# Selective state-space blocks with top-2 routed mixture-of-experts layers

A Trainium2 kernel in raw Bass, and a series of changes to it. Each change is traced through the code, then its result is given.

The kernel keeps the activations of 4096 tokens in the SBUF buffer `X` and runs phases for routing, expert matmuls, combining and the `mamba` block, each in its own `nc.Block()`. In `mamba` the tokens go in `MCH` = 8 chunks of 512: a front part produces the scan inputs of chunk k + 1 while the scan of chunk k and the back part of an earlier chunk run, interleaved by the slots of `ITEMS`. The tensor engine writes two front and two back PSUM banks in turn, counted by `f_w` and `k_w`, and the readers count evacuations in `f_r` and `k_r`. Routing and combining move rows with indirect DMAs issued from GPSIMD, with one `sent` or `landed` semaphore per buffer and choice. Inside a block the order between engines comes from explicit semaphore waits, most of them with targets computed from the chunk or loop index.

## The inputs

The reference program's inputs, by name, type and shape:

~~~text
L0_attn_x: float32 [2, 2048, 256]
L0_attn_in_proj_w: float32 [1024, 256]
L0_attn_conv_w: float32 [512, 4]
L0_attn_conv_b: float32 [512]
L0_attn_x_proj_w: float32 [96, 512]
L0_attn_dt_proj_w: float32 [512, 64]
L0_attn_dt_proj_b: float32 [512]
L0_attn_A_log: float32 [512, 16]
L0_attn_D: float32 [512]
L0_attn_out_proj_w: float32 [256, 512]
L0_attn_c_fc_w: float32 [512, 256]
L0_attn_c_proj_w: float32 [256, 512]
L0_ffn_gate_w: float32 [8, 256]
L0_ffn_gate_b: float32 [8]
L0_ffn_W1: float32 [8, 256, 1024]
L0_ffn_b1: float32 [8, 1024]
L0_ffn_W2: float32 [8, 1024, 256]
L0_ffn_b2: float32 [8, 256]
~~~

## The kernel

This version passes the check below. Parts that the changes do not touch are left out, as marked.

~~~python
import concourse.bass as bass
from concourse import mybir
from contextlib import ExitStack
FP32 = mybir.dt.float32
FP32R = mybir.dt.float32r
BF16 = mybir.dt.bfloat16
U32 = mybir.dt.uint32
ALU = mybir.AluOpType
ACT = mybir.ActivationFunctionType
AX = mybir.AxisListType
P = 128
TOKENS, D = 4096, 256
BATCH = 2
TT = TOKENS // P
DK = D // P
EXPERTS, FF, TOPK = 8, 1024, 2
CAP = 640
ROWS_E = TOPK * CAP
ROWS = EXPERTS * ROWS_E
CH = 256
CPE = ROWS_E // CH
CHT = CH // P
NCHUNK = EXPERTS * CPE
FK = FF // P
FP = FK // 2
DROPPED = 20000
LN_EPS = 1e-5
RMS_EPS = 1.1920928955078125e-07
DI, DS, DC, DR = 512, 16, 4, 64
EK = DI // P
CT = 512
CTT = CT // P
MCH = TOKENS // CT
XPR = DR + 2 * DS
W_IN, W_XP = 0, DK * 2 * DI
W_DT = W_XP + EK * XPR
W_OUT = W_DT + DI
W_FC = W_OUT + EK * D
W_PJ = W_FC + DK * 2 * D
W_ALL = W_PJ + EK * D
C_CW, C_CB, C_DB, C_D, C_AL, C_ALL = 0, 4, 5, 6, 7, 7 + DS
def sem_maker(nc, C, tag):
    def get(name, own=False):
        full = f"{tag}_{name}" if own else f"{tag[0]}_{name}"
        if full not in C["sems"]:
            C["sems"][full] = C["whole"].enter_context(nc.semaphore(full))
        return C["sems"][full]
    return get
def buf_maker(nc, ctx, tag):
    return lambda name, shape, dt=FP32: ctx.enter_context(nc.sbuf_tensor(f"{tag}_{name}", shape, dt))
def chain(eng, sem):
    count = [0]
    def link(instruction):
        count[0] += 1
        instruction.then_inc(sem, 1)
        eng.wait_ge(sem, count[0])
    return link
def route(nc, tag, X, C, PS, R, xrows, x_dram, zero_rows):
    ctx = ExitStack()
    with ctx:
# ... lines 61 to 76 left out
        zcol = sb("zcol", [P, TT])
        base = sb("base", [P, TOPK, EXPERTS])
        slot = sb("slot", [P, TOPK, TT])
        xs = sb("xs", [P, 4, D])
        ixs = sb("ixs", [P, 4, TOPK], U32)
        zrow = sb("zrow", [P, 2048])
        x_in = [sem(f"x_in{q}") for q in range(4)]
        zero_set, zeroed = sem("zero_set"), sem("zeroed")
        dch, var_ok, rstd_ok = sem("dch"), sem("var_ok"), sem("rstd_ok")
        xn_ok, tp_ok, xnT_ok, lgp_ok, lg_ok = sem("xn_ok"), sem("tp_ok"), sem("xnT_ok"), sem("lgp_ok"), sem("lg_ok")
        sh_ok, ex_ok, ohb_ok, cum_ok = sem("sh_ok"), sem("ex_ok"), sem("ohb_ok"), sem("cum_ok")
        xs_ok, turned = sem("xs_ok"), sem("turned")
        sent = [[sem(f"sent{b}_{c}", own=True) for c in range(TOPK)] for b in range(4)]
        block = ctx.enter_context(nc.Block())
        Q = TT // 4
        @block.sync
        def _(sp):
            if x_dram is not None:
                for q in range(4):
                    sp.dma_start(X[:, q * Q:(q + 1) * Q, :],
                                 x_dram[q * Q * P:(q + 1) * Q * P, :].rearrange("(t p) d -> p t d", p=P)).then_inc(x_in[q], 16)
            if zero_rows:
                sp.wait_ge(zero_set, 1)
                rows = 8 * P
                for r in range(ROWS // rows):
                    sp.dma_start(xrows[r * rows:(r + 1) * rows, :].rearrange("(p a) d -> p (a d)", p=P),
                                 zrow[:, :]).then_inc(zeroed, 16)
        @block.vector
        def _(dve):
            V = nc.vector
# ... lines 107 to 118 left out
            V.tensor_tensor(dif, st[:, :, 1], st[:, :, 4], ALU.subtract)
            link(V.tensor_tensor(rstd, st[:, :, 2], st[:, :, 5], ALU.add))
            link(V.tensor_scalar(mean, mean, 0.5, None, ALU.mult))
            link(V.tensor_tensor(dif, dif, dif, ALU.mult))
            link(V.tensor_scalar(dif, dif, 0.25, LN_EPS, ALU.mult, ALU.add))
            V.scalar_tensor_tensor(rstd, rstd, 1.0 / D, dif, ALU.mult, ALU.add).then_inc(var_ok, 1)
            dve.wait_ge(rstd_ok, 1)
            def normed(out, t):
                return V.tensor_scalar(out, X[:, bass.ds(t, 1), :].rearrange("p o d -> p (o d)"),
                                       mean[:, bass.ds(t, 1)], rstd[:, bass.ds(t, 1)], ALU.subtract, ALU.mult)
            with dve.Fori(0, TT // 8, 1) as i:
                for g in range(2):
                    if g == 0:
                        pass
                    for a in range(4):
                        last = normed(xn[:, g, a, :], i * 8 + (g * 4 + a))
                    last.then_inc(xn_ok, 1)
                for g in range(2):
                    dve.wait_ge(lgp_ok, i * 2 + (g + 1))
                    V.tensor_tensor(lg[:, bass.ds(i * 8 + g * 4, 4), :],
                                    PS[:, 4 + g, 0:4 * EXPERTS].rearrange("p (t e) -> p t e", e=EXPERTS),
                                    C["gb"][:, :].unsqueeze(1).to_broadcast([P, 4, EXPERTS]), ALU.add).then_inc(lg_ok, 1)
            dve.wait_ge(lg_ok, TT // 4)
            bc = lambda a: a.unsqueeze(2).to_broadcast([P, TT, EXPERTS])
            link(V.tensor_reduce(red[:, 0, :], lg[:, :, :], AX.X, ALU.max))
            V.tensor_tensor(lg[:, :, :], lg[:, :, :], bc(red[:, 0, :]), ALU.subtract).then_inc(sh_ok, 1)
# ... lines 145 to 180 left out
            link(V.scalar_tensor_tensor(R["w"][:, :, :], R["w"][:, :, :], 0.5, red[:, 2:4, :], ALU.mult, ALU.mult))
            def fill(i, first=False):
                for b in range(4):
                    if not first:
                        for c in range(TOPK):
                            dve.wait_ge(sent[b][c], i * 16)
                    normed(xs[:, b, :], i * 4 + b)
                    V.tensor_copy(ixs[:, b, :], R["idx"][:, :, bass.ds(i * 4 + b, 1)].rearrange("p c o -> p (c o)")).then_inc(xs_ok, 1)
# ... lines 189 to 192 left out
        def _(gp):
            G = nc.gpsimd
            gp.wait_ge(var_ok, 1)
            G.tensor_tensor(rstd, rstd, mhalf, ALU.pow).then_inc(rstd_ok, 1)
            bound = gp.to_reg(ROWS - 1)
            if zero_rows:
                gp.wait_ge(zeroed, 16 * (ROWS // (8 * P)))
            with gp.Fori(0, TT // 4, 1) as i:
                for b in range(4):
                    gp.wait_ge(xs_ok, i * 4 + (b + 1))
                    gp.sem_inc(turned, 1)
                    for c in range(TOPK):
                        G.indirect_dma_start(out=xrows, out_offset=bass.IndirectOffsetOnAxis(ap=ixs[:, b, c:c + 1], axis=0),
                                             in_=xs[:, b, :], in_offset=None, bounds_check=bound,
                                             oob_is_err=False).then_inc(sent[b][c], 16)
            for b in range(4):
                for c in range(TOPK):
                    gp.wait_ge(sent[b][c], 16 * (TT // 4))
        @block.scalar
        def _(act):
            with act.Fori(0, TT // 8, 1) as i:
                for g in range(2):
                    act.wait_ge(tp_ok, i * 2 + (g + 1))
                    nc.scalar.activation(xnT[:, g, :, :], PS[:, 2 * g:2 * g + 2, :], ACT.Copy).then_inc(xnT_ok, 1)
            act.wait_ge(sh_ok, 1)
            nc.scalar.activation(lg[:, :, :], lg[:, :, :], ACT.Exp).then_inc(ex_ok, 1)
        @block.tensor
        def _(pe):
            with pe.Fori(0, TT // 8, 1) as i:
                for g in range(2):
                    pe.wait_ge(xn_ok, i * 2 + (g + 1))
                    for k in range(DK):
                        for a in range(4):
                            last = nc.tensor.transpose(PS[:, 2 * g + k, a * P:(a + 1) * P], xn[:, g, a, k * P:(k + 1) * P],
                                                       C["ident"][:, :])
                    last.then_inc(tp_ok, 1)
                for g in range(2):
                    pe.wait_ge(xnT_ok, i * 2 + (g + 1))
                    for a in range(4):
                        for k in range(DK):
                            last = nc.tensor.matmul(PS[:, 4 + g, a * EXPERTS:(a + 1) * EXPERTS],
                                                    xnT[:, g, k, a * P:(a + 1) * P], C["gate"][:, k, :],
                                                    start=(k == 0), stop=(k == DK - 1))
                    last.then_inc(lgp_ok, 1)
            pe.wait_ge(lg_ok, TT // 4)
            pe.wait_ge(ohb_ok, 1)
            ohf = ohb[:, :, :, :].rearrange("p c t e -> p (c t e)")
            nc.tensor.matmul(PS[:, 0, :], C["upper"][:, :], ohf, start=True, stop=True)
            nc.tensor.matmul(PS[:, 1, :], C["onesb"][:, :], ohf, start=True, stop=True).then_inc(cum_ok, 1)
def experts(nc, tag, C, PS, xrows, yrows, W1, W2, b2):
    ctx = ExitStack()
    with ctx:
# ... lines 245 to 251 left out
        u = sb("u", [P, FP, 2, CH])
        hh = sb("hh", [P, 2, FK, CH], FP32R)
        hl = sb("hl", [P, 2, FK, CH], FP32R)
        ysb = sb("ysb", [P, 2, CHT, D])
        b2_all = sb("b2", [P, EXPERTS, D])
        b2_in = sem("b2_in")
        wraw = [sem(f"wraw{q}") for q in range(4)]
        wh_ok, wl_ok = sem("wh_ok"), sem("wl_ok")
        xin_ok = [sem(f"xin{b}") for b in range(2)]
        xT_ok, xh_ok, xl_ok = sem("xT_ok"), sem("xh_ok"), sem("xl_ok")
        s1_ok, u_ok, hh_ok, hl_ok = sem("s1_ok"), sem("u_ok"), sem("hh_ok"), sem("hl_ok")
        y_ok, yb_ok = sem("y_ok"), sem("yb_ok")
        stored, ysb_free = [sem(f"stored{b}", own=True) for b in range(2)], sem("ysb_free")
        block = ctx.enter_context(nc.Block())
        B_XT, B_S1, B_Y = 0, 1, 5
        TURN = 2 * CPE
        Y0, YB0, YF0 = 1, 2, 2
        def chunks(eng, step):
            with eng.Fori(0, EXPERTS // 2 - 1, 1) as i:
                for c in range(TURN):
                    step(i, c, False)
            for c in range(TURN):
                step(EXPERTS // 2 - 1, c, True)
        @block.sync
        def _(sp):
            def load_x(i, c):
                sp.dma_start(xin[:, c % 2, :, :],
                             xrows[bass.ds(i * (TURN * CH) + c * CH, CH), :].rearrange("(t p) d -> p t d", p=P)).then_inc(xin_ok[c % 2], 16)
            def load_w(e, q):
                if q < 2:
                    src = W1[bass.ds(e, 1), q * P:(q + 1) * P, :].rearrange("o p f -> p (o f)")
                    sp.dma_start(raw[:, q, :], src).then_inc(wraw[q], 16)
                else:
                    src = W2[bass.ds(e, 1), (q - 2) * 4 * P:(q - 1) * 4 * P, :].rearrange("o (j p) d -> p (o j) d", p=P)
                    sp.dma_start(raw[:, q, :].rearrange("p (j d) -> p j d", d=D), src).then_inc(wraw[q], 16)
            load_x(0, 0)
            load_x(0, 1)
            for q in range(4):
                load_w(0, q)
            sp.dma_start(b2_all[:, :, :].rearrange("p e d -> p (e d)"), b2.to_broadcast([P, EXPERTS * D])).then_inc(b2_in, 16)
            def step(i, c, last):
                e2, j = divmod(c, CPE)
                if j < 4 and not (last and e2 == 1):
                    sp.wait_ge(wl_ok, i * 8 + (4 * e2 + j + 1))
                    load_w(i * 2 + (e2 + 1), j)
                if not (last and c + 2 >= TURN):
                    sp.wait_ge(xT_ok, i * TURN + (c + 1))
                    load_x(i, c + 2)
            chunks(sp, step)
        @block.gpsimd
        def _(gp):
            def step(i, c, last):
                gp.wait_ge(yb_ok, i * TURN + (c + 1 + YB0))
                gp.dma_start(yrows[bass.ds(i * (TURN * CH) + c * CH, CH), :].rearrange("(t p) d -> p t d", p=P),
                             ysb[:, c % 2, :, :]).then_inc(stored[c % 2], 16)
                gp.wait_ge(stored[c % 2], i * (16 * CPE) + 16 * (c // 2 + 1))
                gp.sem_inc(ysb_free, 1)
            chunks(gp, step)
        @block.tensor
        def _(pe):
            M = nc.tensor.matmul
            pe.sem_inc(y_ok, Y0)
            def turn(i, c, first=False):
                pe.wait_ge(xin_ok[c % 2], i * (16 * CPE) + 16 * (c // 2 + 1))
                if not first:
# ... lines 317 to 321 left out
                last.then_inc(xT_ok, 1)
            def up(i, c, first=False):
                e2, j = divmod(c, CPE)
                w = e2 % 2
# ... lines 326 to 363 left out
        def _(act):
            A = nc.scalar.activation
# ... lines 366 to 392 left out
        def _(dve):
            V = nc.vector
# ... lines 395 to 403 left out
            def hidden(i, c):
# ... lines 405 to 410 left out
                def low(pair):
                    dve.wait_ge(hh_ok, i * (TURN * FP) + (c * FP + pair + 1))
                    V.scalar_tensor_tensor(hl[:, c % 2, 2 * pair:2 * pair + 2, :], u[:, pair, :, :], 0.0,
                                           hh[:, c % 2, 2 * pair:2 * pair + 2, :].bitcast(FP32), ALU.max, ALU.subtract).then_inc(hl_ok, 1)
                bias(0)
                for pair in range(1, FP):
# ... lines 417 to 419 left out
            def out(i, c):
                e2 = c // CPE
                dve.wait_ge(y_ok, i * TURN + (c + 1 + Y0))
                dve.wait_ge(ysb_free, i * TURN + (c - 1 + YF0))
                b2 = b2_all[:, bass.ds(i * 2 + e2, 1), :].rearrange("p o d -> p (o d)")
                V.tensor_tensor(ysb[:, c % 2, :, :], PS[:, B_Y + c % 2, :].rearrange("p (t d) -> p t d", t=CHT),
# ... lines 426 to 440 left out
                out(i, c)
                if j >= 1 and not (last and e2 == 1):
                    split_w(*((1, i) if e2 == 0 else (0, i + 1)), j - 1)
            chunks(dve, step)
def combine(nc, tag, C, X, R, yrows, out_dram):
    ctx = ExitStack()
    with ctx:
        sem, sb = sem_maker(nc, C, tag), buf_maker(nc, ctx, tag)
        NB = 8
        got = sb("got", [P, NB, TOPK, D])
        ix = sb("ix", [P, NB, TOPK], U32)
        cleared, ix_ok, added, done, turned = sem("cleared"), sem("ix_ok"), sem("added"), sem("done"), sem("turned")
        landed = [[sem(f"landed{b}_{c}", own=True) for c in range(TOPK)] for b in range(NB)]
        block = ctx.enter_context(nc.Block())
        @block.gpsimd
        def _(gp):
            G = nc.gpsimd
            G.memset(got[:, :, :, :], 0.0).then_inc(cleared, 1)
            gp.wait_ge(cleared, 1)
            bound = gp.to_reg(ROWS - 1)
            with gp.Fori(0, TT // NB, 1) as i:
                for b in range(NB):
                    gp.wait_ge(added, i * NB + (b + 1))
                    G.tensor_copy(ix[:, b, :], R["idx"][:, :, bass.ds(i * NB + b, 1)].rearrange("p c o -> p (c o)")).then_inc(ix_ok, 1)
                    gp.wait_ge(ix_ok, i * NB + (b + 1))
                    gp.sem_inc(turned, 1)
                    for c in range(TOPK):
                        G.indirect_dma_start(out=got[:, b, c, :], out_offset=None, in_=yrows,
                                             in_offset=bass.IndirectOffsetOnAxis(ap=ix[:, b, c:c + 1], axis=0),
                                             bounds_check=bound, oob_is_err=False).then_inc(landed[b][c], 16)
        @block.vector
        def _(dve):
            V = nc.vector
            dve.sem_inc(added, NB)
            with dve.Fori(0, TT // NB, 1) as i:
                for b in range(NB):
                    x = X[:, bass.ds(i * NB + b, 1), :].rearrange("p o d -> p (o d)")
                    for c in range(TOPK):
                        dve.wait_ge(landed[b][c], i * 16 + 16)
                        w = R["w"][:, c, bass.ds(i * NB + b, 1)]
                        last = V.scalar_tensor_tensor(x, got[:, b, c, :], w, x, ALU.mult, ALU.add)
                        if c == 0:
                            last.then_inc(done, 1)
                            dve.wait_ge(done, i * NB + (b + 1))
                    last.then_inc(added, 1)
        if out_dram is not None:
            @block.sync
            def _(sp):
                stored = sem("stored")
                Q = TT // 4
                for q in range(4):
                    sp.wait_ge(added, NB + (q + 1) * Q)
                    sp.dma_start(out_dram[q * Q * P:(q + 1) * Q * P, :].rearrange("(t p) d -> p t d", p=P),
                                 X[:, q * Q:(q + 1) * Q, :]).then_inc(stored, 16)
                sp.wait_ge(stored, 64)
def mamba(nc, X, C, PS, mamba_w, mamba_c, bc_dram):
    ctx = ExitStack()
    with ctx:
        sem, sb = sem_maker(nc, C, "m"), buf_maker(nc, ctx, "m")
        MW = sb("MW", [P, W_ALL])
        mc = sb("mc", [P, EK, C_ALL])
        A = sb("A", [P, EK, DS])
# ... lines 503 to 508 left out
        XI = sb("XI", [P, EK, DC - 1 + CT])
        U = sb("U", [P, EK, CT])
# ... lines 511 to 513 left out
        XR = sb("XR", [P, CTT, D])
        XP = sb("XP", [P, CTT, D])
        ssq = sb("ssq", [P, CTT])
        SZ = sb("SZ", [P, 2, EK, CT])
        DT = sb("DT", [P, 2, EK, CT])
        DTU = sb("DTU", [P, 2, EK, CT])
        dA = sb("dA", [P, EK, CT])
        dB = sb("dB", [P, EK, CT])
        H = sb("H", [P, EK, CT])
        G = sb("G", [P, EK, CT])
        ST = sb("ST", [P, DS, EK])
        NBC = 2
        BC = sb("BC", [P, NBC, 2, CT])
        sp1 = sb("sp1", [P, 2, CT])
        XD = sb("XD", [P, CT])
        w_in, c_in, dch, a_raw, a_ok, diag_ok = (sem(n) for n in ("w_in", "c_in", "dch", "a_raw", "a_ok", "diag_ok"))
        var_ok, rstd_ok, ms_ok, rrms_ok = (sem(n) for n in ("var_ok", "rstd_ok", "ms_ok", "rrms_ok"))
        f_w, f_r = sem("f_w"), sem("f_r")
        k_w, k_r = sem("k_w"), sem("k_r")
        xr_ok, tail_ok, u_ok, sz_ok = sem("xr_ok"), sem("tail_ok"), sem("u_ok"), sem("sz_ok")
        sp_abs, sp_exp, sp_ln, dt_ok, dtu_ok = (sem(n) for n in ("sp_abs", "sp_exp", "sp_ln", "dt_ok", "dtu_ok"))
        bc_out = sem("bc_out")
        bc_in = [sem(f"bc_in{b}") for b in range(NBC)]
        dA_ok, dB_ok, scanned, g_ok, g_read, kept = (sem(n) for n in ("dA_ok", "dB_ok", "scanned", "g_ok", "g_read", "kept"))
        yz_ok, xn_ok, sq_ok, v_ok, rs_ok, hr_ok, q_ok, xa_ok = (sem(n) for n in (
            "yz_ok", "xn_ok", "sq_ok", "v_ok", "rs_ok", "hr_ok", "q_ok", "xa_ok"))
        block = ctx.enter_context(nc.Block())
        B_F, B_K, B_Y = 0, 2, 4
        F_USE = {use: n for n, use in enumerate(
            [("T", 0), ("T", 1), ("x", 0), ("x", 1), ("x", 2), ("x", 3), ("z", 0), ("z", 1), ("conv", 0), ("conv", 1),
             ("conv", 2), ("conv", 3), ("z", 2), ("z", 3), ("xp", 0), ("dt", 0), ("dt", 1), ("dt", 2), ("dt", 3)])}
        K_USE = {use: n for n, use in enumerate(
            [("out", 0), ("out", 1), ("T", 0), ("T", 1), ("fc", 0), ("fc", 1), ("fc", 2), ("fc", 3), ("pj", 0), ("pj", 1)])}
        NF, NK = len(F_USE), len(K_USE)
        KR0 = 2
        ITEMS = {
            0: ["F_xr", "F_T"], 1: ["F_x01"], 2: ["F_x23"], 3: ["K_out"], 4: ["F_z01", "K_sq"], 5: ["F_c0", "K_v"],
            6: ["F_c1", "K_hr"], 7: ["K_T", "F_c2"], 8: ["F_c3"], 9: ["F_z23", "F_silu"], 10: ["K_fc01"], 11: ["K_fc23"],
            12: ["F_xp"], 13: ["F_dt"], 14: ["K_pj"],
        }
        FRONT = [p for s in sorted(ITEMS) for p in ITEMS[s] if p[0] == "F"]
        BACK = [p for s in sorted(ITEMS) for p in ITEMS[s] if p[0] == "K"]
        def run(eng, turn, front, back):
            for p in FRONT:
                front(p, 0, 0)
            turn(0, 0, True, False)
            with eng.Fori(0, MCH // 2 - 1, 1) as i:
                turn(i * 2 + 1, 1, True, True)
                turn(i * 2 + 2, 0, True, True)
            turn(MCH - 1, 1, False, True)
            for p in ["K_yz"] + BACK:
# ... lines 565 to 571 left out
        def is_first(k):
            return isinstance(k, int) and k == 0
        def f_bank(use, rows=P):
            return PS[0:rows, B_F + F_USE[use] % 2, :]
        def k_bank(use):
            return PS[:, B_K + K_USE[use] % 2, :]
        def weights(at, width, tile, lo, n):
            return MW[:, at + tile * width + lo:at + tile * width + lo + n]
        @block.sync
        def _(sp):
            sp.dma_start(mc[:, :, :], mamba_c).then_inc(c_in, 16)
            sp.dma_start(MW[:, :], mamba_w).then_inc(w_in, 16)
            def load(k, s):
                src = bc_dram[bass.ds(k, 1), :, s:s + 1, :].rearrange("o j q t -> (o q) j t")
                sp.dma_start(BC[:, s % NBC, :, :], src.to_broadcast([P, 2, CT])).then_inc(bc_in[s % NBC], 16)
            def front(p, k, par):
                if p == "F_xp":
                    sp.wait_ge(f_r, k * NF + (F_USE["xp", 0] + 1))
                    sp.dma_start(bc_dram[bass.ds(k, 1), :, :, :].rearrange("o j s t -> (o j s) t"),
                                 XD[DR:XPR, :]).then_inc(bc_out, 16)
            def back(p, k, par):
                pass
            def turn(k, par, has_front, has_back):
                sp.wait_ge(bc_out, k * 16 + 16)
                for s in range(DS):
                    if s >= NBC or not is_first(k):
                        sp.wait_ge(g_ok, k * (2 * DS) + 2 * (s - NBC + 1))
                    load(k, s)
                    if s == 14 and has_front:
                        front("F_xp", k + 1, 1 - par)
            run(sp, turn, front, back)
        @block.tensor
        def _(pe):
            M = nc.tensor.matmul
            pe.sem_inc(k_r, KR0)
            pe.wait_ge(w_in, 16)
            pe.wait_ge(diag_ok, 1)
            def front(p, k, par):
                def bank_free(use):
                    if not (is_first(k) and F_USE[use] < 2):
                        pe.wait_ge(f_r, k * NF + (F_USE[use] - 1))
                if p == "F_T":
                    pe.wait_ge(xr_ok, k + 1)
                    for d in range(DK):
                        bank_free(("T", d))
                        for t in range(CTT):
                            last = nc.tensor.transpose(f_bank(("T", d))[:, t * P:(t + 1) * P], XR[:, t, d * P:(d + 1) * P], C["ident"][:, :])
                        last.then_inc(f_w, 1)
                elif p[:3] in ("F_x", "F_z") and p[3:] in ("01", "23"):
                    for n in (int(p[3]), int(p[4])):
                        use = (p[2], n)
                        pe.wait_ge(f_r, k * NF + 2)
                        bank_free(use)
                        for d in range(DK):
                            last = M(f_bank(use), weights(W_IN, 2 * DI, d, (0 if p[2] == "x" else DI) + n * P, P), xrT[:, d, :],
                                     start=(d == 0), stop=(d == DK - 1))
                        last.then_inc(f_w, 1)
                elif p[:3] == "F_c":
                    use = ("conv", int(p[3]))
                    pe.wait_ge(f_r, k * NF + (F_USE["x", 3] + 1))
                    bank_free(use)
                    for tap in range(DC):
                        last = M(f_bank(use), taps[:, use[1], tap, :], XI[:, use[1], tap:tap + CT], start=(tap == 0), stop=(tap == DC - 1))
                    last.then_inc(f_w, 1)
                elif p == "F_xp":
                    use = ("xp", 0)
                    pe.wait_ge(u_ok, k + 1)
                    bank_free(use)
                    for e in range(EK):
                        last = M(f_bank(use, XPR), weights(W_XP, XPR, e, 0, XPR), U[:, e, :], start=(e == 0), stop=(e == EK - 1))
                    last.then_inc(f_w, 1)
                elif p == "F_dt":
                    pe.wait_ge(f_r, k * NF + (F_USE["xp", 0] + 1))
                    for n in range(EK):
                        bank_free(("dt", n))
                        M(f_bank(("dt", n)), MW[0:DR, W_DT + n * P:W_DT + (n + 1) * P], XD[0:DR, :], start=True, stop=True).then_inc(f_w, 1)
            def back(p, k, par):
                def bank_free(use):
                    pe.wait_ge(k_r, k * NK + (K_USE[use] - 1 + KR0))
                if p in ("K_out", "K_pj"):
                    kind, at = ("out", W_OUT) if p == "K_out" else ("pj", W_PJ)
                    pe.wait_ge(*((yz_ok, k * 2 + 2) if p == "K_out" else (q_ok, k * 2 + 2)))
                    for a in range(2):
                        bank_free((kind, a))
# ... lines 656 to 660 left out
                elif p == "K_T":
                    pe.wait_ge(hr_ok, k + 1)
                    for d in range(DK):
                        bank_free(("T", d))
# ... lines 665 to 667 left out
                elif p[:4] == "K_fc":
                    pe.wait_ge(k_r, k * NK + (K_USE["T", 1] + 1 + KR0))
                    for n in (int(p[4]), int(p[5])):
                        bank_free(("fc", n))
# ... lines 672 to 689 left out
        def _(act):
            def F(out, in_, func, **kw):
                return nc.scalar.activation(out, in_, func, **kw)
# ... lines 693 to 695 left out
            exp_set()
            F(A[:, :, :], mc[:, :, C_AL:C_AL + DS], ACT.Exp).then_inc(a_raw, 1)
            act.wait_ge(a_ok, 1)
            def evac(use, k, out, **kw):
                act.wait_ge(f_w, k * NF + (F_USE[use] + 1))
                F(out, f_bank(use), kw.pop("func", ACT.Copy), **kw).then_inc(f_r, 1)
            def front(p, k, par):
                if p == "F_T":
                    for d in range(DK):
                        evac(("T", d), k, xrT[:, d, :])
                elif p in ("F_x01", "F_x23"):
                    act.wait_ge(tail_ok, k + 1)
                    for n in (int(p[3]), int(p[4])):
                        evac(("x", n), k, XI[:, n, DC - 1:])
                elif p in ("F_z01", "F_z23"):
                    if not (isinstance(k, int) and k < 2):
                        act.wait_ge(yz_ok, k * 2 - 2)
                    for n in (int(p[3]), int(p[4])):
                        evac(("z", n), k, SZ[:, par, n, :])
                elif p[:3] == "F_c":
                    if not is_first(k):
                        act.wait_ge(dtu_ok, k * 2)
                    n = int(p[3])
                    evac(("conv", n), k, U[:, n, :], func=ACT.Identity, bias=mc[:, n, C_CB:C_CB + 1])
                elif p == "F_silu":
                    act.wait_ge(f_r, k * NF + (F_USE["z", 3] + 1))
                    F(U[:, :, :], U[:, :, :], ACT.Silu).then_inc(u_ok, 1)
                    F(SZ[:, par, :, :], SZ[:, par, :, :], ACT.Silu).then_inc(sz_ok, 1)
                    exp_set()
                elif p == "F_xp":
                    if not is_first(k):
                        act.wait_ge(bc_out, k * 16)
                    act.wait_ge(f_w, k * NF + (F_USE["xp", 0] + 1))
                    F(XD[0:XPR, :], f_bank(("xp", 0), XPR), ACT.Copy).then_inc(f_r, 1)
                elif p == "F_dt":
                    for pair in range(2):
                        if not (is_first(k) and pair == 0):
                            act.wait_ge(dt_ok, k * 2 + pair)
                        for n in (2 * pair, 2 * pair + 1):
                            act.wait_ge(f_w, k * NF + (F_USE["dt", n] + 1))
                            bias = mc[:, n, C_DB:C_DB + 1]
                            F(DT[:, par, n, :], f_bank(("dt", n)), ACT.Relu, bias=bias)
                            F(sp1[:, n % 2, :], f_bank(("dt", n)), ACT.Abs, bias=bias).then_inc(f_r, 1)
                        act.wait_ge(f_r, k * NF + (F_USE["dt", 2 * pair + 1] + 1))
                        F(sp1[:, :, :], sp1[:, :, :], ACT.Exp, scale=-1.0).then_inc(sp_exp, 1)
                        act.wait_ge(sp_exp, k * 2 + (pair + 1))
                        F(sp1[:, :, :], sp1[:, :, :], ACT.Ln, bias=1.0).then_inc(sp_ln, 1)
            def back(p, k, par):
                if p == "K_sq":
                    act.wait_ge(k_r, k * NK + 2 + KR0)
                    for t in range(CTT):
                        last = F(XR[:, t, :], XP[:, t, :], ACT.Square, accum_out=ssq[:, t:t + 1])
                    last.then_inc(sq_ok, 1)
                elif p == "K_T":
                    for d in range(DK):
                        act.wait_ge(k_w, k * NK + (K_USE["T", d] + 1))
                        F(hT[:, d, :], k_bank(("T", d)), ACT.Copy).then_inc(k_r, 1)
                elif p[:4] == "K_fc":
                    for n in (int(p[4]), int(p[5])):
                        act.wait_ge(k_w, k * NK + (K_USE["fc", n] + 1))
                        F(T3[:, n, :], k_bank(("fc", n)), ACT.Copy).then_inc(k_r, 1)
            def decay(k, par, s):
                if s == 0:
                    act.wait_ge(dt_ok, k * 2 + 2)
                for e in range(EK):
                    if not (is_first(k) and s == 0):
                        act.wait_ge(scanned, k * (DS * EK) + ((s - 1) * EK + e + 1))
                    F(dA[:, e, :], DT[:, par, e, :], ACT.Exp, scale=A[:, e, s:s + 1]).then_inc(dA_ok, 1)
            def turn(k, par, has_front, has_back):
                decay(k, par, 0)
                for s in range(DS):
                    if s + 1 < DS:
                        decay(k, par, s + 1)
# ... lines 769 to 771 left out
        def _(gp):
            G_ = nc.gpsimd
            gp.wait_ge(var_ok, 1)
            G_.tensor_tensor(rstd, rstd, mhalf, ALU.pow).then_inc(rstd_ok, 1)
            gp.wait_ge(ms_ok, 1)
            G_.tensor_tensor(rrms, rrms, mhalf, ALU.pow).then_inc(rrms_ok, 1)
            def front(p, k, par):
                pass
            def back(p, k, par):
                if p == "K_v":
                    gp.wait_ge(v_ok, k + 1)
                    G_.tensor_tensor(ssq[:, :], ssq[:, :], mhalf[:, 0:CTT], ALU.pow).then_inc(rs_ok, 1)
            def turn(k, par, has_front, has_back):
                gp.wait_ge(dtu_ok, k * 2 + 2)
                for s in range(DS):
                    gp.wait_ge(bc_in[s % NBC], k * (16 * DS // NBC) + 16 * (s // NBC + 1))
                    for pair in range(2):
                        if not (is_first(k) and s == 0):
                            gp.wait_ge(scanned, k * (DS * EK) + ((s - 1) * EK + 2 * pair + 2))
                        es = slice(2 * pair, 2 * pair + 2)
                        G_.tensor_tensor(dB[:, es, :], DTU[:, par, es, :], BC[:, s % NBC, 0:1, :].to_broadcast([P, 2, CT]),
                                         ALU.mult).then_inc(dB_ok, 1)
                    items(s, k, par, has_front, has_back, front, back)
            run(gp, turn, front, back)
        @block.vector
        def _(dve):
            V = nc.vector
            link = chain(dve, dch)
            V.memset(mhalf, -0.5)
            link(V.memset(mask[:, :].bitcast(mybir.dt.int32), -1))
            V.memset(ST[:, :, :], 0.0)
            V.memset(XI[:, :, 0:DC - 1], 0.0).then_inc(tail_ok, 1)
            with dve.Fori(0, TT, 1) as t:
                V.bn_stats(st[:, bass.ds(t, 1), :].rearrange("p o s -> p (o s)"),
                           X[:, bass.ds(t, 1), :].rearrange("p o d -> p (o d)"))
            for k in range(0, MCH, MCH // BATCH):
                link(V.memset(mask[:, k:k + 1].bitcast(mybir.dt.int32), 0))
            dve.wait_ge(c_in, 16)
            for e in range(EK):
                for tap in range(DC):
                    V.tensor_scalar(taps[:, e, tap, :], C["ident"][:, :], mc[:, e, C_CW + tap:C_CW + tap + 1], None, ALU.mult)
                last = V.tensor_scalar(skip[:, e, :], C["ident"][:, :], mc[:, e, C_D:C_D + 1], None, ALU.mult)
            last.then_inc(diag_ok, 1)
            link(V.tensor_tensor(mean, st[:, :, 1], st[:, :, 4], ALU.add))
            V.tensor_tensor(var, st[:, :, 1], st[:, :, 4], ALU.subtract)
            link(V.tensor_tensor(rstd, st[:, :, 2], st[:, :, 5], ALU.add))
            link(V.tensor_scalar(mean, mean, 0.5, None, ALU.mult))
            link(V.tensor_tensor(var, var, var, ALU.mult))
            link(V.tensor_scalar(var, var, 0.25, None, ALU.mult))
            link(V.scalar_tensor_tensor(var, rstd, 1.0 / D, var, ALU.mult, ALU.add))
            V.tensor_scalar(rstd, var, LN_EPS, None, ALU.add).then_inc(var_ok, 1)
            dve.wait_ge(a_raw, 1)
            V.tensor_scalar(A[:, :, :], A[:, :, :], -1.0, None, ALU.mult).then_inc(a_ok, 1)
            dve.wait_ge(rstd_ok, 1)
            link(V.tensor_tensor(rrms, rstd, rstd, ALU.mult))
            link(V.tensor_tensor(rrms, rrms, var, ALU.mult))
            V.tensor_scalar(rrms, rrms, RMS_EPS, None, ALU.add).then_inc(ms_ok, 1)
            dve.wait_ge(rrms_ok, 1)
            link(V.tensor_tensor(rrms, rrms, rstd, ALU.mult))
# ... lines 831 to 835 left out
            def front(p, k, par):
                if p == "F_xr":
                    for t in range(CTT):
                        last = V.tensor_scalar(XR[:, t, :], tile(k, t), col(mean, k, t), col(rrms, k, t), ALU.subtract, ALU.mult)
                    last.then_inc(xr_ok, 1)
                    if not is_first(k):
                        dve.wait_ge(f_r, k * NF)
                        V.tensor_tensor(XI[:, :, 0:DC - 1].bitcast(U32), XI[:, :, CT:].bitcast(U32),
                                        mask[:, bass.ds(k, 1)].unsqueeze(2).to_broadcast([P, EK, DC - 1]),
                                        ALU.bitwise_and).then_inc(tail_ok, 1)
                elif p == "F_dt":
                    for pair in range(2):
                        es = slice(2 * pair, 2 * pair + 2)
                        dve.wait_ge(sp_ln, k * 2 + (pair + 1))
                        V.tensor_tensor(DT[:, par, es, :], DT[:, par, es, :], sp1[:, :, :], ALU.add).then_inc(dt_ok, 1)
                        dve.wait_ge(dt_ok, k * 2 + (pair + 1))
                        V.tensor_tensor(DTU[:, par, es, :], DT[:, par, es, :], U[:, es, :], ALU.mult).then_inc(dtu_ok, 1)
            def back(p, k, par):
                if p == "K_yz":
                    dve.wait_ge(sz_ok, k + 1)
                    for pair in range(2):
                        es = slice(2 * pair, 2 * pair + 2)
                        dve.wait_ge(g_read, k * (2 * DS) + (2 * DS - 1 + pair))
                        V.tensor_tensor(T3[:, es, :], PS[:, B_Y + 2 * pair:B_Y + 2 * pair + 2, :], SZ[:, par, es, :], ALU.mult).then_inc(yz_ok, 1)
                elif p == "K_out":
                    for t in range(CTT):
# ... lines 862 to 864 left out
                    for a in range(2):
                        dve.wait_ge(k_w, k * NK + (K_USE["out", a] + 1))
                        xp = XP[:, 2 * a:2 * a + 2, :]
                        V.tensor_tensor(xp, xp, k_bank(("out", a)).rearrange("p (t d) -> p t d", t=2), ALU.add).then_inc(k_r, 1)
                elif p == "K_v":
                    dve.wait_ge(sq_ok, k + 1)
                    V.tensor_scalar(ssq[:, :], ssq[:, :], 1.0 / D, RMS_EPS, ALU.mult, ALU.add).then_inc(v_ok, 1)
                elif p == "K_hr":
                    dve.wait_ge(rs_ok, k + 1)
                    for t in range(CTT):
                        last = V.tensor_scalar(XR[:, t, :], XP[:, t, :], ssq[:, t:t + 1], None, ALU.mult)
                    last.then_inc(hr_ok, 1)
                elif p[:4] == "K_fc":
                    pair = int(p[4]) // 2
                    es = slice(2 * pair, 2 * pair + 2)
                    dve.wait_ge(k_r, k * NK + (K_USE["fc", 2 * pair + 1] + 1 + KR0))
                    V.scalar_tensor_tensor(T3[:, es, :], T3[:, es, :], 0.0, T3[:, es, :], ALU.max, ALU.mult).then_inc(q_ok, 1)
                elif p == "K_pj":
                    V.tensor_tensor(tile(k, 0, CTT), tile(k, 0, CTT), XP[:, :, :], ALU.add).then_inc(xa_ok, 1)
# ... lines 884 to 911 left out
def build(nc, x, gate, gate_b, b1, b2, w1, w2, mamba_w, mamba_c, out):
    ctx = ExitStack()
    with ctx:
        keep = buf_maker(nc, ctx, "keep")
        X = keep("X", [P, TT, D])
        C = {
# ... lines 918 to 922 left out
        R = {"w": keep("w", [P, TOPK, TT]), "idx": keep("idx", [P, TOPK, TT], U32)}
        PS = ctx.enter_context(nc.psum_tensor("PS", [P, 8, 512], FP32))
        xrows = nc.dram_tensor("xrows", (ROWS, D), FP32, kind="Internal").ap()
        yrows = nc.dram_tensor("yrows", (ROWS, D), FP32, kind="Internal").ap()
# ... lines 927 to 930 left out
        bc_dram = nc.dram_tensor("bc_rows", (MCH, 2, DS, CT), FP32, kind="Internal").ap()
# ... lines 932 to 940 left out
        def _(gp):
            start = 0
            for n in range(1, len(numbers) + 1):
                if n == len(numbers) or numbers[n] != numbers[n - 1] + 1:
                    gp.sem_clear(range(numbers[start], numbers[n - 1] + 1))
                    start = n
def setup(nc, C, gate, gate_b, b1):
    ctx = ExitStack()
    with ctx:
        sem = sem_maker(nc, C, "s")
        loaded, made = sem("loaded"), sem("made")
        ints = ctx.enter_context(nc.sbuf_tensor("ints", [P, 2, EXPERTS], mybir.dt.int32))
        block = ctx.enter_context(nc.Block())
        @block.sync
        def _(sp):
            sp.dma_start(C["gate"][:, :, :], gate).then_inc(loaded, 16)
            sp.dma_start(C["gb"][:, :], gate_b.to_broadcast([P, EXPERTS])).then_inc(loaded, 16)
            sp.dma_start(C["b1"][:, :], b1).then_inc(loaded, 16)
            sp.wait_ge(loaded, 48)
        @block.gpsimd
        def _(gp):
            G = nc.gpsimd
            G.memset(C["ident"][:, :], 0.0)
            G.memset(C["upper"][:, :], 1.0)
            G.memset(C["onesb"][:, :], 1.0)
            G.iota(ints[:, 0, :], pattern=[[-1, EXPERTS]], base=EXPERTS, channel_multiplier=0)
            G.iota(ints[:, 1, :], pattern=[[ROWS_E, EXPERTS]], base=0, channel_multiplier=0).then_inc(made, 1)
            gp.wait_ge(made, 1)
            G.affine_select(out=C["ident"][:, :], in_=C["ident"][:, :], compare_op=ALU.not_equal, fill=1.0,
                            base=0, pattern=[[-1, P]], channel_multiplier=1)
            G.affine_select(out=C["upper"][:, :], in_=C["upper"][:, :], compare_op=ALU.is_ge, fill=0.0,
                            base=0, pattern=[[1, P]], channel_multiplier=-1)
            G.tensor_copy(C["rank"][:, :], ints[:, 0, :])
            G.tensor_copy(C["region"][:, :], ints[:, 1, :]).then_inc(made, 1)
def kernel(**inputs):
# ... lines 976 to 979 left out
    def g(name):
        return np.asarray(inputs[name])
# ... lines 982 to 1005 left out
    for name, a in arrays.items():
        feed[name] = np.ascontiguousarray(a)
        args.append(nc.dram_tensor(name, a.shape, _mybir.dt.from_np(a.dtype), kind="ExternalInput").ap())
    args.append(nc.dram_tensor("out", (TOKENS, D), _mybir.dt.float32, kind="ExternalOutput").ap())
# ... lines 1010 to 1013 left out
~~~

## The check

Each version is built for the chip and then run in the instruction-level simulator with its race detector on. The run must end, and the outputs must be finite and agree with the reference within bounds. A version can fail by a data race (a PSUM bank conflict among them), a semaphore race, a deadlock, NaN or inf, wrong values, a read of memory that it has not written, or a refusal by the build. The simulator fills memory that was never written with NaN and refuses most reads of bytes that still belong to an earlier tile.

## Change 1, to the kernel above

~~~diff
--- before.py
+++ after.py
@@ -128,8 +128,6 @@
                                        mean[:, bass.ds(t, 1)], rstd[:, bass.ds(t, 1)], ALU.subtract, ALU.mult)
             with dve.Fori(0, TT // 8, 1) as i:
                 for g in range(2):
-                    if g == 0:
-                        pass
                     for a in range(4):
                         last = normed(xn[:, g, a, :], i * 8 + (g * 4 + a))
                     last.then_inc(xn_ok, 1)
@@ -746,6 +744,11 @@
                     for t in range(CTT):
                         last = F(XR[:, t, :], XP[:, t, :], ACT.Square, accum_out=ssq[:, t:t + 1])
                     last.then_inc(sq_ok, 1)
+                elif p == "K_hr":
+                    act.wait_ge(rs_ok, k + 1)
+                    for t in range(CTT):
+                        last = F(XR[:, t, :], XP[:, t, :], ACT.Copy, scale=ssq[:, t:t + 1])
+                    last.then_inc(hr_ok, 1)
                 elif p == "K_T":
                     for d in range(DK):
                         act.wait_ge(k_w, k * NK + (K_USE["T", d] + 1))
~~~

The change drops a no-op `if` in `route` and gives the scalar engine in `mamba` a `K_hr` branch that waits on `rs_ok`, scales `XP` by `ssq` into `XR`, and increments `hr_ok`. Two things are to be checked: whether `XR` has a single, ordered writer between `rs_ok` and the `K_T` transposes, and whether `hr_ok` rises by exactly the one per `k` that the tensor engine's wait counts.

Slot 6 of `ITEMS` carries `K_hr`, and the vector engine's `back` already has a branch for it: `dve.wait_ge(rs_ok, k + 1)`, then `CTT` = 4 `V.tensor_scalar` writes into `XR[:, t, :]`. The new scalar branch waits on `act.wait_ge(rs_ok, k + 1)` and writes the same four tiles. `rs_ok` rises once per k, on GPSIMD's `pow`, and releases both engines together. Inside the two branches neither engine waits for the other, and each raises `hr_ok` only behind its last tile. So two engines write `XR` with no semaphore between them, a data race at the first `K_hr`.

`hr_ok` now gets one increment from each engine, two per k, while `K_T` waits with `pe.wait_ge(hr_ok, k + 1)`. At k = 0 the engine that finishes first releases the tensor engine while the other may still be writing; at k = 1 the target of 2 was already reached by k = 0. This second fault is met later, because `K_T` stands in slot 7. The two products are equal, but the early release would harm a chip as well.

Verdict: it fails with a data race.

Result: the version failed with a data race.

~~~text
RaceCondition: Single-core race (core 0)
WRITE(m_XR) without proper synchronization with prior op WRITE(m_XR) which is DVE instruction #958, but this WRITE is only synchronized with DVE instructions through #954.
Prior Instruction I-9157 : DVE TensorScalarPtr wait:S[m_rs_ok]>=R[DVE_tmp_8740] out=[dt.float32@m_XR_set:[[1024, 128], [1, 256]]] in=[dt.float32@m_XP_set:[[1024, 128], [1, 256]], dt.float32@m_ssq_set:[[4, 128], [1, 1]]] op0=AluOpType.mult reverse0=False op1=AluOpType.bypass reverse1=False apply_transpose=False is_tensor_scalar_addr=False is_scalar_tensor_tensor=False is_tensor_tensor_scan=False negate_second_output=False 
[cut]
~~~

## Change 2, to the kernel above

~~~diff
--- before.py
+++ after.py
@@ -128,8 +128,6 @@
                                        mean[:, bass.ds(t, 1)], rstd[:, bass.ds(t, 1)], ALU.subtract, ALU.mult)
             with dve.Fori(0, TT // 8, 1) as i:
                 for g in range(2):
-                    if g == 0:
-                        pass
                     for a in range(4):
                         last = normed(xn[:, g, a, :], i * 8 + (g * 4 + a))
                     last.then_inc(xn_ok, 1)
@@ -609,7 +607,7 @@
             def front(p, k, par):
                 def bank_free(use):
                     if not (is_first(k) and F_USE[use] < 2):
-                        pe.wait_ge(f_r, k * NF + (F_USE[use] - 1))
+                        pe.wait_ge(f_r, k * NF + max(F_USE[use] - 1, 0))
                 if p == "F_T":
                     pe.wait_ge(xr_ok, k + 1)
                     for d in range(DK):
~~~

The change drops a no-op `if` in `route` and floors the offset in the tensor engine's front `bank_free` wait on `f_r` at zero, which alters the target for `("T", 0)`. Two things are to be checked: whether `f_r` can reach `k * NF` without any work that follows this wait, and whether the `("dt", 3)` reads of the shared bank are over before the `("T", 0)` transposes write it.

`f_r` rises only on the scalar engine: 14 times through `evac` (2 `T`, 4 `x`, 4 `z`, 4 `conv`), once in `F_xp` and four times on `ACT.Abs` in `F_dt`, which makes 19 = `NF` per k. Only `("T", 0)` has index 0, so only its target moves, from k * 19 - 1 to k * 19. Before that wait stands `pe.wait_ge(xr_ok, k + 1)`. The vector engine raises `xr_ok` in `F_xr`, after its `F_dt` of k - 1 has waited for `sp_ln` at 2k. The scalar engine's `Ln` behind that count follows `act.wait_ge(f_r, k * NF + (F_USE["dt", 2 * pair + 1] + 1))`, which for k - 1 and pair 1 is k * 19. So `f_r` has the new target before the tensor engine asks for it, and no later work is needed.

`("dt", 3)` has index 18 and `("T", 0)` index 0, so both use bank 0 of the front pair. The 19th increment of k - 1 sits on the `Abs` that reads `("dt", 3)`, behind its `Relu` on a FIFO queue. The new target counts that increment, so the reads precede the transposes. The dropped `if` held only `pass`.

Verdict: it passes the check.

Result: the version passed the check.

## Change 3, on top of change 2

~~~diff
--- before.py
+++ after.py
@@ -128,6 +128,8 @@
                                        mean[:, bass.ds(t, 1)], rstd[:, bass.ds(t, 1)], ALU.subtract, ALU.mult)
             with dve.Fori(0, TT // 8, 1) as i:
                 for g in range(2):
+                    if g == 0:
+                        pass
                     for a in range(4):
                         last = normed(xn[:, g, a, :], i * 8 + (g * 4 + a))
                     last.then_inc(xn_ok, 1)
@@ -543,11 +545,12 @@
         K_USE = {use: n for n, use in enumerate(
             [("out", 0), ("out", 1), ("T", 0), ("T", 1), ("fc", 0), ("fc", 1), ("fc", 2), ("fc", 3), ("pj", 0), ("pj", 1)])}
         NF, NK = len(F_USE), len(K_USE)
+        NTAP = EK * (DC - 1)
         KR0 = 2
         ITEMS = {
-            0: ["F_xr", "F_T"], 1: ["F_x01"], 2: ["F_x23"], 3: ["K_out"], 4: ["F_z01", "K_sq"], 5: ["F_c0", "K_v"],
-            6: ["F_c1", "K_hr"], 7: ["K_T", "F_c2"], 8: ["F_c3"], 9: ["F_z23", "F_silu"], 10: ["K_fc01"], 11: ["K_fc23"],
-            12: ["F_xp"], 13: ["F_dt"], 14: ["K_pj"],
+            0: ["F_xr", "F_T"], 1: ["F_x01"], 2: ["F_x23", "F_c01"], 3: ["K_out", "F_c23"], 4: ["F_z01", "K_sq"], 5: ["K_v"],
+            6: ["F_z23", "K_hr"], 7: ["F_silu", "K_T"], 9: ["K_fc01"], 10: ["K_fc23"], 11: ["F_xp"], 12: ["F_dt"],
+            13: ["K_pj"],
         }
         FRONT = [p for s in sorted(ITEMS) for p in ITEMS[s] if p[0] == "F"]
         BACK = [p for s in sorted(ITEMS) for p in ITEMS[s] if p[0] == "K"]
~~~

The change restores a no-op `if`, defines `NTAP`, and rearranges `ITEMS`, replacing the four `F_c` items with `F_c01` and `F_c23` and moving other items to new slots. Two things are to be checked: whether the `F_c` branches on the tensor and scalar engines process all four `conv` uses under the new names, and whether the order of `FRONT` matches the `F_USE` numbering behind the `f_w` and `f_r` waits.

Both `F_c` branches take their use from one character: `use = ("conv", int(p[3]))` on the tensor engine and `n = int(p[3])` on the scalar engine. `F_c01` therefore handles `conv` 0 alone and `F_c23` handles `conv` 2 alone. Uses 1 and 3 are never written or evacuated, so each k would give 17 counts where `NF` is 19.

`F_USE` still numbers `z` 0 and 1 as 6 and 7, ahead of `conv` 0 as 8, but `FRONT` now runs `F_c01` directly after `F_x23` and before `F_z01`. In the k = 0 prologue the two `T` and four `x` uses bring `f_w` and `f_r` to 6. At `F_c01` the tensor engine passes its wait for `f_r` at 6, then `bank_free` waits for 8 - 1 = 7. The scalar engine, after its sixth evacuation, also enters `F_c01`, where `evac` waits for `f_w` at 8 + 1 = 9.

The seventh `f_r` must come from the scalar engine, which is held until three more `f_w`; those must come from the tensor engine, which is held on that seventh `f_r`. The circle closes in the first prologue, before the missing uses 1 and 3 can matter.

Verdict: it deadlocks.

Result: the version deadlocked.

~~~text
DeadlockException: Deadlock detected!
simulate(): machine quiescent with 42 timeline(s) still parked — deadlock:
  core 0 I-15655: parked on DeviceAcquire { device: Engine { engine: Activation, component: WAIT_STAGE }, role: OTHER, parts: DeviceParts { mask: 65535, mode: 0 } }
  core 0 I-4917: parked on SemWait { wait: SyncWait { sync_type: semaphore, id: 183, ant_name: Some("m_f_r"), wait_mode: sem_ge_imm, wait_value: Some(15), wait_reg: None }, receive_overhead_ns: 0 }
  core 0 I-5313: parked on DeviceAcquire { device: Engine { engine: PE, component: WAIT_STAGE }, role: OTHER, parts: DeviceParts { mask: 65535, mode: 0 } }
  core 0 I-5313: parked on SemWait { wait: SyncWait { sync_type: semaphore, id: 183, ant_name: Some("m_f_r"), wait_mode: sem_ge_imm, wait_value: Some(7), wait_reg: None }, receive_overhead_ns: 29 }
[cut]
~~~

## Change 4, to the kernel above

~~~diff
--- before.py
+++ after.py
@@ -753,7 +753,9 @@
                 elif p[:4] == "K_fc":
                     for n in (int(p[4]), int(p[5])):
                         act.wait_ge(k_w, k * NK + (K_USE["fc", n] + 1))
-                        F(T3[:, n, :], k_bank(("fc", n)), ACT.Copy).then_inc(k_r, 1)
+                        F(T3[:, n, :], k_bank(("fc", n)), ACT.Relu).then_inc(k_r, 1)
+                    act.wait_ge(k_r, k * NK + (K_USE["fc", n] + 1 + KR0))
+                    F(T3[:, n - 1:n + 1, :], T3[:, n - 1:n + 1, :], ACT.Square).then_inc(q_ok, 1)
             def decay(k, par, s):
                 if s == 0:
                     act.wait_ge(dt_ok, k * 2 + 2)
~~~

The change makes the scalar engine's `K_fc` evacuate with Relu instead of Copy, wait on `k_r`, square the `T3` pair in place, and increment `q_ok`. Two things are to be checked: whether each `T3` pair is squared exactly once, with scalar and vector accesses ordered, and whether `q_ok` rises by two per `k` in total, as the `K_pj` wait on `k * 2 + 2` assumes.

The scalar engine evacuates both banks of a pair with Relu, waits for `k_r` at k * 10 + `K_USE["fc", n]` + 1 + 2 with n = 1 or 3, and squares `T3[:, n - 1:n + 1, :]` in place. The vector engine's `K_fc` branch is still there: it waits for `k_r` at `K_USE["fc", 2 * pair + 1] + 1 + KR0`, the same 8 or 10 above k * 10, and rewrites `T3[:, es, :]`, the same two tiles, with `ALU.max, ALU.mult`. One `k_r` value releases both, and neither waits for the other. The scalar `Square` reads `T3` while the vector engine writes it, which is a data race. A chip is harmed too: run one after the other, the two yield the fourth power of the Relu.

`q_ok` rises once per pair on each engine, four times per k, while `K_pj` waits for `k * 2 + 2`. At k = 7, the last back part, the target of 16 was already passed by earlier k, so that wait can be met before pair 1 is squared. This second fault is met later, since `K_pj` stands in slot 14 and the `K_fc` items in slots 10 and 11.

Verdict: it fails with a data race.

Result: the version failed with a data race.

~~~text
RaceCondition: Single-core race (core 0)
READ(m_T3) without proper synchronization with prior op WRITE(m_T3) which is DVE instruction #990, but this READ is only synchronized with DVE instructions through #986.
Prior Instruction I-9292 : DVE TensorScalarPtr wait:S[m_k_r]>=R[DVE_tmp_9289] out=[dt.float32@m_T3_set:[[2048, 128], [1, 1024]]] in=[dt.float32@m_T3_set:[[2048, 128], [1, 1024]], 0, dt.float32@m_T3_set:[[2048, 128], [1, 1024]]] op0=AluOpType.max reverse0=False op1=AluOpType.mult reverse1=False apply_transpose=False is_tensor_scalar_addr=False is_scalar_tensor_tensor=True is_tensor_tensor_scan=False negate_second_output=False  update:S[m_q_ok]++1
[cut]
~~~
